# Softmax denominators: inversion rerouted from Vector-engine block transposes to a ScalarE evacuation, SBUF-to-SBUF DMAs and a short reciprocal

A Trainium2 kernel in raw Bass, reviewed for correctness before it was run.

## The reference

~~~python
import numpy as np
import jax
import jax.numpy as jnp
def _softmax(x, axis=-1):
    return jax.nn.softmax(x, axis=axis)
def _gelu(x):
    return jax.nn.gelu(x, approximate=True)
def _silu(x):
    return jax.nn.silu(x)
def _sigmoid(x):
    return jax.nn.sigmoid(x)
def _layernorm(x, axis=-1, eps=1e-05):
    m = jnp.mean(x, axis=axis, keepdims=True)
    v = jnp.var(x, axis=axis, keepdims=True)
    return (x - m) / jnp.sqrt(v + eps)
def _scatter_add(tgt, idx, src, axis=0):
    return tgt.at[idx].add(src)
def _segment_sum(src, seg, n):
    return jax.ops.segment_sum(src, seg, n)
kernel_name = 'mk_xattn_ffn_d1_seqx_r4_92d52c'
def setup_inputs(seed: int=0):
    np.random.seed(seed)
    _w = jnp.asarray
    def _rec_inputs():
        import jax
        import jax.numpy as jnp
        _rk = jax.random.key(seed)
        x = 7.22e-05 + 1 * jax.random.normal(jax.random.fold_in(_rk, 1), (16, 256, 512), jnp.float32)
        _lenS = 256 - jax.random.randint(jax.random.fold_in(_rk, 7), (16,), 0, max(1, 256 // 4) + 1, jnp.int32)
        _lenS2 = 256 - jax.random.randint(jax.random.fold_in(_rk, 8), (16,), 0, max(1, 256 // 4) + 1, jnp.int32)
        _ctx_2048P = jax.random.normal(jax.random.fold_in(_rk, 11), (16, 16, 512), jnp.float32)
        _ctx_2048c = jax.random.dirichlet(jax.random.fold_in(_rk, 511), 0.3 * jnp.ones((16,), jnp.float32), (16, 256))
        _ctx_2048t = jnp.einsum('bsk,bkd->bsd', _ctx_2048c, _ctx_2048P)
        _ctx_2048t = _ctx_2048t * jax.lax.rsqrt(jnp.mean(jnp.square(_ctx_2048t)) + 1e-12) * 0.953939
        ctx_2048 = 4.13588e-05 + 0.999923 * (_ctx_2048t + 0.3 * jax.random.normal(jax.random.fold_in(_rk, 611), (16, 256, 512), jnp.float32))
        return (x, ctx_2048)
    x, ctx_2048 = _rec_inputs()
    def _L0_xattn_setup():
        import jax, jax.numpy as jnp
        import numpy as np
        N_HEAD = 8
        key = jax.random.key(seed)
        k1, k2, k3 = jax.random.split(key, 3)
        b, d, m = (4, 256, 512)
        c, n = (256, 512)
        q = jax.random.normal(k1, (b, d, m), dtype=jnp.float32)
        k = jax.random.normal(k2, (d // d * b, d, n), dtype=jnp.float32).reshape(b, d, n)
        v = jax.random.normal(k3, (b, c, n), dtype=jnp.float32)
        return {'q': q, 'k': k, 'v': v}
    _L0_xattn_all = _L0_xattn_setup()
    _L0_xattn_in = {k: v for k, v in _L0_xattn_all.items() if k in ()}
    del _L0_xattn_all
    def _L0_ffn_setup():
        import jax, jax.numpy as jnp
        import numpy as np
        D_MODEL = 512
        D_FF = 2048
        def _act_quant(x):
            scale = 127.0 / jnp.clip(jnp.max(jnp.abs(x), axis=-1, keepdims=True), 1e-05)
            xq = jnp.clip(jnp.round(x * scale), -128.0, 127.0) / scale
            return x + jax.lax.stop_gradient(xq - x)
        def _weight_quant(w):
            scale = 1.0 / jnp.clip(jnp.mean(jnp.abs(w)), 1e-05)
            wq = jnp.clip(jnp.round(w * scale), -1.0, 1.0) / scale
            return w + jax.lax.stop_gradient(wq - w)
        def _bitlinear(x, w):
            return jnp.einsum('bsd,fd->bsf', _act_quant(x), _weight_quant(w))
        key = jax.random.key(seed)
        k_x, k_w1, k_w2 = jax.random.split(key, 3)
        x = jax.random.normal(k_x, (4, 1024, D_MODEL), dtype=jnp.float32)
        W1 = jax.random.normal(k_w1, (D_FF, D_MODEL), dtype=jnp.float32) / np.sqrt(D_MODEL)
        W2 = jax.random.normal(k_w2, (D_MODEL, D_FF), dtype=jnp.float32) / np.sqrt(D_FF)
        return {'x': x, 'W1': W1, 'W2': W2}
    _L0_ffn_all = _L0_ffn_setup()
    _L0_ffn_in = {k: v for k, v in _L0_ffn_all.items() if k in ('W1', 'W2')}
    del _L0_ffn_all
    return {'x': x, 'ctx_2048': ctx_2048, 'L0_ffn_W1': _L0_ffn_in['W1'], 'L0_ffn_W2': _L0_ffn_in['W2']}
def reference(x, ctx_2048, L0_ffn_W1, L0_ffn_W2):
    import jax
    import jax.numpy as jnp
    def _L0_xattn_ref(q, k, v):
        import jax, jax.numpy as jnp
        import numpy as np
        N_HEAD = 8
        b, d, m = q.shape
        c = v.shape[1]
        h = N_HEAD
        qh = q.reshape(b * h, d // h, m)
        kh = k.reshape(b * h, d // h, -1)
        vh = v.reshape(b * h, c // h, -1)
        scale = 1.0 / jnp.sqrt(jnp.asarray(d // h, dtype=q.dtype))
        qk = jnp.einsum('bdm,bdn->bmn', qh, kh) * scale
        sm = jax.nn.softmax(qk, axis=-1)
        ret = jnp.einsum('bmn,bcn->bcm', sm, vh)
        return ret.reshape(b, c, m)
    def _L0_ffn_ref(x, W1, W2):
        import jax, jax.numpy as jnp
        import numpy as np
        D_MODEL = 512
        D_FF = 2048
        def _act_quant(x):
            scale = 127.0 / jnp.clip(jnp.max(jnp.abs(x), axis=-1, keepdims=True), 1e-05)
            xq = jnp.clip(jnp.round(x * scale), -128.0, 127.0) / scale
            return x + jax.lax.stop_gradient(xq - x)
        def _weight_quant(w):
            scale = 1.0 / jnp.clip(jnp.mean(jnp.abs(w)), 1e-05)
            wq = jnp.clip(jnp.round(w * scale), -1.0, 1.0) / scale
            return w + jax.lax.stop_gradient(wq - w)
        def _bitlinear(x, w):
            return jnp.einsum('bsd,fd->bsf', _act_quant(x), _weight_quant(w))
        h = jax.nn.silu(_bitlinear(x, W1))
        return _bitlinear(h, W2)
    x = x + _L0_xattn_ref(_layernorm(x, axis=-1), ctx_2048, ctx_2048)
    x = x + _L0_ffn_ref(_layernorm(x, axis=-1), L0_ffn_W1, L0_ffn_W2)
    return x
_drawn_inputs = setup_inputs
def setup_inputs(seed=0):
    import zlib
    import numpy as np
    out = dict(_drawn_inputs(seed))
    spreads = {}
    factors = {}
    for name, (base, spread) in spreads.items():
        noise = np.random.default_rng([zlib.crc32(name.encode()), seed]).standard_normal(out[name].shape)
        drawn = base * np.exp(spread * noise) if base else spread * noise
        out[name] = jnp.asarray(drawn.astype(out[name].dtype))
    for name, factor in factors.items():
        out[name] = (out[name] * factor).astype(out[name].dtype)
    return out
~~~

## The kernel before

This version passed the check below.

Parts that the change does not touch are left out, as marked.

~~~python
import concourse.bass as bass
from concourse import mybir
from contextlib import ExitStack
from struct import pack, unpack
B, S, D = 16, 256, 512
HEADS = 8
DH = S // HEADS
F = 2048
P = 128
TILES = B * S // P
TH = P // DH
NC = D // P
UNITS = NC * TH
FC = F // D
FG = F // P
RING = 4
MXB = 3
STB = 2
STACK = 16 * 3
EPS = 1e-5
EARLY = 2
MINUS_ONES = unpack("f", pack("HH", 0xBC00, 0xBC00))[0]
OFFSET = 1536.0
MAGIC = 1.5 * 2.0 ** 23 + 0x6600
LEVELS = 127.0
SCALE = DH ** -0.5
Q_UP = 2.0
K_UP = 2.0 ** 13
PLAN = dict(
    key_squares=[-49],
    key_norm=[-47],
    stats_x=[-63],
    aggregate=[-58],
    rstd=[-55],
    xn=[-55],
    key_scale=[-44],
    kh=[-43],
    qh=[-47],
    kl=[-36],
    ql=[-45],
    maxima=[-23, -22, -21, -20, -20, -20, -18, -18, -17, -13, -13, -12, -11, -10, -10, -9],
    ct=[-7],
    ct_evac=[-7],
    ct_low=[-4],
    values=[17, 17, 18, 19],
    sums=[6, 7, 8, 9, 11, 12, 13, 13],
    denominators=[18, 18],
    invert=[20],
    attend=[24],
    residual=[21],
    norm2=[25],
    norm2b=[25],
    rstd2=[23],
    xn2=[23],
    absmax2=[25],
    scale2=[26],
    quantise=[24],
    xqt=[27],
    xqt_evac=[26],
    first=[28, 29, 31, 32],
    tanh=[28, 29, 31, 31],
    gate=[30, 31, 32, 32],
    hidden_max=[32, 32, 33, 33],
    hidden_scale=[33],
    hidden_quantise=[32, 37],
    ht=[35, 37],
    ht_evac=[35, 38],
    second=[37, 38, 40, 42],
    finish=[46],
    max_read=[-21, -20, -20, -18, -18, -18, -17, -16, -11, -9, -8, -8, -8, -7, -7, -7],
    key_scale_b=[-4],
    moments=[-54],
    moments2=[25],
    scale2_b=[26],
    invert_b=[22],
    invert_c=[23],
    hidden_scale_b=[33],
    hidden_scale_c=[34],
    hidden_scale_d=[34],
    rescale=[42],
    quantise_act=[33, 33],
    key_rsqrt=[-49],
    load=[-30],
    load_v=[43],
    stack_qh=[3],
    stack_kh=[2],
    stack_ql=[4],
    stack_kl=[5],
    xr=[50],
    crow=[30],
    store=[104],
)
SHIFT = {}
WEIGHTS = dict(
    load=[-89, -49, -15, 1, 19, 23, 39, 40],
    rows=[-93, -88, -70, 9],
    abs=[-92, -44, -43, -31, -9, -1, 11, 14],
    sum=[-28, 16],
    sum_pe=[-31, 15],
    quantise=[-32, -30, -15, -6, 17, 17, 18, 35],
    convert=[-27, -16, -6, 5, 18, 20, 21, 34],
)
ORDER = {
    'pool': ['rstd2', 'ql', 'rstd', 'key_rsqrt', 'xn2', 'quantise', 'hidden_quantise', 'xn',
        'residual', 'sums', 'finish'],
    'act': ['ct_evac', 'tanh', 'key_squares', 'rescale', 'kh', 'qh', 'xqt_evac', 'quantise_act',
        'ht_evac'],
    'dve': ['attend', 'scale2', 'invert_b', 'hidden_max', 'key_scale', 'moments', 'hidden_scale_c',
        'ct_low', 'invert_c', 'key_scale_b', 'norm2', 'aggregate', 'hidden_scale', 'norm2b',
        'moments2', 'hidden_scale_d', 'scale2_b', 'invert', 'max_read', 'absmax2', 'kl',
        'hidden_scale_b', 'gate', 'stats_x'],
    'pe': ['maxima', 'denominators', 'first', 'ht', 'values', 'key_norm', 'second', 'xqt', 'ct'],
    'sp': ['load', 'stack_kl', 'stack_ql', 'store', 'stack_kh', 'xr', 'load_v', 'stack_qh', 'crow'],
}
def position(step, n, tile):
    return UNITS * tile + PLAN[step][n] + SHIFT.get(step, {}).get(tile, NONE)[n]
NONE = [0] * UNITS
DUE = {}
for _step in PLAN:
    for _tile in reversed(range(TILES)):
        for _n in range(len(PLAN[_step])):
            DUE.setdefault((_step, position(_step, _n, _tile)), []).append((_tile, (_n,) if len(PLAN[_step]) > 1 else ()))
def due(slot, u, step):
    return [(tile - slot.b, n) for tile, n in DUE.get((step, UNITS * slot.b + u), ())]
class Slot:
    def __init__(self, b):
        self.b = b
    def has(self, off):
        return 0 <= self.b + off < TILES
    def at(self, per_tile, off, more):
        return per_tile * (self.b + off) + more
    def lap(self, off, each):
        return each * ((self.b + off) // RING + 1)
    def half(self, off):
        return 16 * ((self.b + off) // 2 + 1)
    def ring(self, off):
# ... lines 137 to 141 left out
def build(nc, x, ctx_in, values_t, w1t_in, w2t_in, out):
    f32 = mybir.dt.float32
    f16 = mybir.dt.float16
    ALU = mybir.AluOpType
    ACT = mybir.ActivationFunctionType
    AX = mybir.AxisListType
    x_t = x.rearrange("b (t p) d -> (b t) p d", p=P)
    xi_t = x.rearrange("b (t h j) d -> (b t) j h d", h=TH, j=DH)
    ci_t = ctx_in.rearrange("b (t h j) d -> (b t) j h d", h=TH, j=DH)
    o_t = out.rearrange("b (t p) d -> (b t) p d", p=P)
    stack = ExitStack()
    with stack:
        def sb(name, shape, dt):
            return stack.enter_context(nc.sbuf_tensor(name, shape, dt))
        def pb(name, shape, dt):
            return stack.enter_context(nc.psum_tensor(name, shape, dt))
        def sem(name):
            return stack.enter_context(nc.semaphore(name))
        xs = sb("xs", [P, RING, D], f32)
        xr = sb("xr", [P, 2, D], f32)
        cs = sb("cs", [P, RING, D], f32)
        xn = sb("xn", [P, 2, D], f32)
        qh = sb("qh", [P, 2, D], f16)
        ql = sb("ql", [P, 2, D], f16)
        kh = sb("kh", [P, 2, D], f16)
        kl = sb("kl", [P, 2, D], f16)
        ks = sb("ks", [P, RING, TH, D], f16)
        qs = sb("qs", [P, RING, TH, D], f16)
        squares = sb("squares", [P, D], f16)
        vt = sb("vt", [P, 2, NC, P], f32)
        probs = sb("probs", [P, NC, TH, D], f32)
        sums = sb("sums", [P, 2, TH, D], f32)
        dspread = sb("dspread", [P, D // DH, DH], f32)
        rspread = sb("rspread", [P, D // DH], f32)
        rden = sb("rden", [P, D], f32)
        att = sb("att", [P, 2, D], f32)
        xn2 = sb("xn2", [P, D], f32)
        xqt = sb("xqt", [P, NC, P], f16)
        late = sb("late", [P, 16 * D], f32)
        x1 = late[:, 0:RING * D].rearrange("p (r d) -> p r d", d=D)
        hu = late[:, RING * D:RING * D + F]
        xqm = late[:, 8 * D:10 * D].rearrange("p (r d) -> p r d", d=D)
        th = late[:, 10 * D:12 * D].rearrange("p (r d) -> p r d", d=D)
        ys = late[:, 12 * D:14 * D].rearrange("p (r d) -> p r d", d=D)
        hqt = late[:, 14 * D:16 * D].bitcast(f16).rearrange("p (g t) -> p g t", t=P)
# ... lines 187 to 189 left out
        mx = sb("mx", [P, RING, P], f32)
        crow = sb("crow", [UNITS, 2, 2, P], f16)
        bn1 = sb("bn1", [P, RING, 6], f32)
        mv1 = sb("mv1", [P, RING, 2], f32)
# ... lines 194 to 196 left out
        sm2 = sb("sm2", [P, RING, 8], f32)
        hmx = sb("hmx", [P, RING, FC], f32)
        sm3 = sb("sm3", [P, RING, 8], f32)
        wst = sb("wst", [P, 2, 12], f32)
# ... lines 201 to 204 left out
        NEGMU, VEPS, RSTD, KSUM, _, KCLAMP, INVK, ESC = range(8)
        AM, AMC, SQ, HZ = range(3, 7)
        HMAX, HS, HR, QS, FO = range(5)
# ... lines 208 to 212 left out
        bank_a = pb("bank_a", [P, D], f32)
        bank_b = pb("bank_b", [P, D], f32)
        x_loaded = [sem(f"x_loaded{r}") for r in range(RING)]
        c_loaded = [sem(f"c_loaded{r}") for r in range(RING)]
# ... lines 217 to 221 left out
        consts = sem("consts")
        consts0 = sem("consts0")
        minus_ones = sem("minus_ones")
        x_stats = sem("x_stats")
        x_aggregated = sem("x_aggregated")
        x_moments = sem("x_moments")
        k_exponent = sem("k_exponent")
        kl_done = sem("kl_done")
        x_rstd = sem("x_rstd")
        k_rsqrt = sem("k_rsqrt")
        xn_done = sem("xn_done")
        ql_done = sem("ql_done")
        dn_spread = sem("dn_spread")
        dn_inverted = sem("dn_inverted")
        rden_done = sem("rden_done")
        attended = sem("attended")
        x1_stats = sem("x1_stats")
        x1_aggregated = sem("x1_aggregated")
        x1_moments = sem("x1_moments")
        token_max = sem("token_max")
        token_clamped = sem("token_clamped")
        token_scale = sem("token_scale")
        token_step = sem("token_step")
        x1_done = sem("x1_done")
        x1_rstd = sem("x1_rstd")
        xn2_done = sem("xn2_done")
        xqm_done = sem("xqm_done")
# ... lines 249 to 285 left out
        WS = 4
# ... lines 287 to 291 left out
        def _(sp):
            def fetch(slot, off):
                r = slot.ring(off)
                t = slot.at(1, off, 0)
                wait(sp, kl_done, slot, 1, off - RING, 1)
                sp.dma_start(cs[:, r, :], ci_t[t, :, :, :]).then_inc(c_loaded[r], 16)
                wait(sp, xn_done, slot, 1, off - RING, 1)
                sp.dma_start(xs[:, r, :], xi_t[t, :, :, :]).then_inc(x_loaded[r], 16)
            def load(slot, off):
                if slot.b + off >= EARLY:
                    fetch(slot, off)
            def load_values(slot, off):
                k = slot.ring(off) % 2
                wait(sp, pv_done, slot, NC, off - 2, NC)
                sp.dma_start(vt[:, k, :, :], values_t[slot.at(1, off, 0), :, :, :]).then_inc(vt_loaded[k], 16)
            def stack_rows(slot, off, part, done, dst, groups, stacked):
                r, k = slot.ring(off), slot.ring(off) % 2
                wait(sp, st_done, slot, UNITS, off - RING, UNITS)
                wait(sp, done, slot, 1, off, 1)
                for g in groups:
                    sp.dma_start(dst[DH * g:DH * (g + 1), r, :, :], part[:, k, :]).then_inc(stacked[r], 16)
            def stack_qh(slot, off):
                stack_rows(slot, off, qh, qh_done, qs, (0, 1), q_stacked)
            def stack_kh(slot, off):
                stack_rows(slot, off, kh, kh_done, ks, (0, 2), k_stacked)
            def stack_ql(slot, off):
                stack_rows(slot, off, ql, ql_done, qs, (2,), q_stacked)
            def stack_kl(slot, off):
                stack_rows(slot, off, kl, kl_done, ks, (1,), k_stacked)
            def residual_rows(slot, off):
                k = slot.ring(off) % 2
                wait(sp, x1_done, slot, 1, off - 2, 1)
                sp.dma_start(xr[:, k, :], x_t[slot.at(1, off, 0), :, :]).then_inc(xr_loaded[k], 16)
            def maxima_rows(slot, off):
                r, k = slot.ring(off), slot.ring(off) % 2
                wait(sp, ct_low, slot, 1, off, 1)
                for a in range(2):
                    sp.dma_start(qs[3 * DH + a:3 * DH + a + 1, r, :, :].rearrange("o h m -> o (h m)"), crow[:, k, a, :]).then_inc(c_stacked[r], 16)
            def store(slot, off):
                k = slot.ring(off) % 2
                wait(sp, y_done, slot, 1, off, 1)
                sp.dma_start(o_t[slot.at(1, off, 0), :, :], ys[:, k, :]).then_inc(y_stored[k], 16)
            def weights_load(k, q):
                part = slice(q * F, (q + 1) * F)
                if k == 1:
                    sp.wait_ge(w_conv, q + 1)
                sp.dma_start(wraw[:, part], (w1t_in, w2t_in)[k][:, part]).then_inc(w_loaded[k][q], 16)
            weights = [(WEIGHTS["load"][NC * k + q], weights_load, k, q) for k in range(2) for q in range(NC)]
            def run(slot):
                steps = {"load": load, "load_v": load_values, "stack_qh": stack_qh, "stack_kh": stack_kh, "stack_ql": stack_ql,
                         "stack_kl": stack_kl, "xr": residual_rows, "crow": maxima_rows, "store": store}
                for u in range(UNITS):
                    for name in ORDER["sp"]:
                        for off, number in due(slot, u, name):
                            steps[name](slot, off, *number)
                    for at, step, *which in weights:
                        if at == UNITS * slot.b + u:
                            step(*which)
            for r in range(2):
                sp.sem_inc(y_stored[r], 16)
            for t in range(EARLY):
                fetch(Slot(t), 0)
            for b in range(-6, TILES + 8):
                run(Slot(b))
            for r in range(2):
                sp.wait_ge(y_stored[r], 16 * (TILES // 2 + 1))
        def users(*steps):
            order = sorted((position(step, n, t), ORDER["pe"].index(step), -t, n, step, done, per_tile * t + m)
                           for step, n, done, per_tile, m in steps for t in range(TILES))
            return {(step, n, -t): (before[5], before[6]) for before, (_, _, t, n, step, _, _) in zip(order, order[1:])}
        BANK_A = users(("key_norm", 0, key_clamped, 1, 1), ("ht", 0, ht_evac, 2, 1), ("ht", 1, ht_evac, 2, 2),
                       ("ct", 0, ct_low, 1, 1), ("xqt", 0, xqt_evac, 1, 1),
                       ("first", 1, gate_done, FC, 2), ("first", 3, gate_done, FC, 4))
        BANK_B = users(("denominators", 0, dn_spread, 1, 1), ("first", 0, gate_done, FC, 1), ("first", 2, gate_done, FC, 3),
                       ("second", 0, y_scaled, 1, 1))
        def bank_free(engine, users, slot, off, step, n=0):
            if (step, n, slot.b + off) in users:
                engine.wait_ge(*users[step, n, slot.b + off])
        @block.gpsimd
        def _(pool):
            pool.memset(idf[:, :], 0.0).then_inc(consts0, 1)
            pool.memset(idh[:, :], 0.0).then_inc(consts0, 1)
            pool.memset(ones[:, :], 1.0).then_inc(consts, 1)
            pool.memset(half[:, :], -0.5).then_inc(consts, 1)
            pool.memset(mx[:, :, :], 0.0).then_inc(consts, 1)
            pool.wait_ge(consts0, 2)
# ... lines 378 to 381 left out
            def rstd(slot, off):
                sm = sm1[:, slot.ring(off), :]
                wait(pool, x_moments, slot, 2, off, 2)
                pool.tensor_tensor(sm[:, RSTD:RSTD + 1], sm[:, VEPS:VEPS + 1], half[:, :], ALU.pow).then_inc(x_rstd, 1)
            def key_rsqrt(slot, off):
                sm = sm1[:, slot.ring(off), :]
                wait(pool, key_clamped, slot, 1, off, 1)
                pool.tensor_tensor(sm[:, INVK:INVK + 1], sm[:, KCLAMP:KCLAMP + 1], half[:, :], ALU.pow).then_inc(k_rsqrt, 1)
            def normalise(slot, off):
                r, k = slot.ring(off), slot.ring(off) % 2
# ... lines 392 to 396 left out
            def query_low(slot, off):
                k = slot.ring(off) % 2
                wait(pool, qh_done, slot, 1, off, 1)
                if slot.has(off - 2):
                    pool.wait_ge(q_stacked[slot.ring(off - 2)], slot.lap(off - 2, STACK))
                pool.tensor_tensor(ql[:, k, :], xn[:, k, :], qh[:, k, :], ALU.subtract).then_inc(ql_done, 1)
            def pair_sum(slot, off, n):
                pair, h = divmod(n, TH)
                if h == 0:
                    wait(pool, dn_done, slot, 2, off - 1, pair + 1)
                wait(pool, exp_done, slot, UNITS, off, TH * (2 * pair + 1) + h + 1)
                pool.tensor_tensor(sums[:, pair, h, :], probs[:, 2 * pair, h, :], probs[:, 2 * pair + 1, h, :],
                                   ALU.add).then_inc(sum_done, 1)
            def residual(slot, off):
                r = slot.ring(off)
                wait(pool, attended, slot, 1, off, 1)
                if slot.b + off == 0:
                    pool.wait_ge(w_conv, NC + 1)
                pool.wait_ge(xr_loaded[r % 2], slot.half(off))
                pool.tensor_tensor(x1[:, r, :], att[:, r % 2, :], xr[:, r % 2, :], ALU.add).then_inc(x1_done, 1)
            def rstd2(slot, off):
                sm = sm2[:, slot.ring(off), :]
                wait(pool, x1_moments, slot, 2, off, 2)
                pool.tensor_tensor(sm[:, RSTD:RSTD + 1], sm[:, VEPS:VEPS + 1], half[:, :], ALU.pow).then_inc(x1_rstd, 1)
            def normalise2(slot, off):
                r = slot.ring(off)
# ... lines 423 to 464 left out
        def _(act):
            def exp(slot, u):
# ... lines 467 to 470 left out
                if h == 0:
                    wait(act, pv_done, slot, NC, -1, c + 1)
                wait(act, sum_done, slot, 2 * TH, -1, TH * (c // 2) + h + 1)
                wait(act, st_done, slot, UNITS, 0, u + 1)
                act.activation(probs[:, c, h, :], st[slot.at(UNITS, 0, u) % STB][:, :], ACT.Exp, scale=sm1[:, r, ESC:ESC + 1]).then_inc(exp_done, 1)
            def key_squares(slot, off):
                r = slot.ring(off)
                act.wait_ge(c_loaded[r], slot.lap(off, 16))
                wait(act, sq_done, slot, 1, off, 0)
                act.activation(squares[:, :], cs[:, r, :], ACT.Square, accum_out=sm1[:, r, KSUM:KSUM + 1]).then_inc(sq_done, 1)
            def key_high(slot, off):
# ... lines 482 to 484 left out
                wait(act, k_rsqrt, slot, 1, off, 1)
                act.activation(kh[:, k, :], cs[:, r, :], ACT.Copy, scale=sm1[:, r, INVK:INVK + 1]).then_inc(kh_done, 1)
            def query_high(slot, off):
                k = slot.ring(off) % 2
                if slot.has(off - 2):
                    act.wait_ge(q_stacked[slot.ring(off - 2)], slot.lap(off - 2, STACK))
                wait(act, xn_done, slot, 1, off, 1)
                act.copy(qh[:, k, :], xn[:, k, :]).then_inc(qh_done, 1)
            def hidden_evac(slot, off, g):
                if slot.b + off == 0 and g == 0:
                    act.wait_ge(w_conv, 2 * NC)
                wait(act, ht_done, slot, 2, off, g + 1)
                act.activation(hqt[:, FG // 2 * g:FG // 2 * (g + 1), :], bank_a[:, :].bitcast(f16).rearrange("p (c t) -> p c t", t=P),
                               ACT.Copy, bias=-OFFSET).then_inc(ht_evac, 1)
            def hidden_quantise_act(slot, off, n):
                part = hu[:, (2 * n + 1) * D:(2 * n + 2) * D]
                wait(act, hidden_factor, slot, 1, off, 1)
                act.activation(part, part, ACT.Copy, bias=MAGIC, scale=sm3[:, slot.ring(off), QS:QS + 1]).then_inc(hqa_done, 1)
            def maxima_evac(slot, off):
                wait(act, ct_done, slot, 1, off, 1)
                if slot.has(off - 2):
                    act.wait_ge(c_stacked[slot.ring(off - 2)], slot.lap(off - 2, 32))
                act.copy(crow[:, slot.ring(off) % 2, 0, :], bank_a[0:UNITS, 0:P]).then_inc(ct_evac, 1)
            def tokens_evac(slot, off):
                wait(act, xqt_done, slot, 1, off, 1)
                act.activation(xqt[:, :, :], bank_a[:, 0:D // 2].bitcast(f16).rearrange("p (c t) -> p c t", t=P),
                               ACT.Copy, bias=-OFFSET).then_inc(xqt_evac, 1)
            def tanh(slot, off, fc):
                bank = (bank_b, bank_a)[fc % 2]
                wait(act, f1_done, slot, FC, off, fc + 1)
                wait(act, gate_done, slot, FC, off, fc - 1)
                if fc == 0:
                    wait(act, token_step, slot, 1, off, 1)
                act.activation(th[:, fc % 2, :], bank[:, :], ACT.Tanh,
                               scale=sm2[:, slot.ring(off), HZ:HZ + 1]).then_inc(tanh_done, 1)
            def rescale(slot, off):
                r, k = slot.ring(off), slot.ring(off) % 2
                wait(act, f2_done, slot, FC, off, FC)
                wait(act, out_factor, slot, 1, off, 1)
                act.wait_ge(y_stored[k], slot.half(off))
                act.activation(ys[:, k, :], bank_b[:, :], ACT.Copy, scale=sm3[:, r, FO:FO + 1]).then_inc(y_scaled, 1)
            def weights_abs(k, q):
                act.wait_ge(w_loaded[k][q], 16)
                if q + k:
                    act.wait_ge(w_abs, NC * k + q)
                act.activation(w2t[:, 0:NC, :], wraw[:, q * F:(q + 1) * F].rearrange("p (c d) -> p c d", d=D), ACT.Abs,
                               accum_out=wst[:, k, q:q + 1]).then_inc(w_abs, 1)
            def weights_convert(k, q):
                act.wait_ge(w_quant[k], 2 * q + 2)
                dst = w1t[:, q:q + 1, :].rearrange("p c f -> p (c f)") if k == 0 else w2t[:, NC * q:NC * (q + 1), :].rearrange("p g d -> p (g d)")
                act.activation(dst, low_half(wraw[:, q * F:(q + 1) * F]), ACT.Copy, bias=-OFFSET).then_inc(w_conv, 1)
            weights = ([(WEIGHTS["abs"][NC * k + q], weights_abs, k, q) for k in range(2) for q in range(NC)] +
                       [(WEIGHTS["convert"][NC * k + q], weights_convert, k, q) for k in range(2) for q in range(NC)])
            def run(slot):
                steps = {"ct_evac": maxima_evac, "key_squares": key_squares,
                         "kh": key_high, "qh": query_high, "ht_evac": hidden_evac,
                         "xqt_evac": tokens_evac, "tanh": tanh, "rescale": rescale,
                         "quantise_act": hidden_quantise_act}
                for u in range(UNITS):
                    if slot.has(0):
                        exp(slot, u)
                    for name in ORDER["act"]:
                        for off, number in due(slot, u, name):
                            steps[name](slot, off, *number)
                    for at, step, *which in weights:
                        if at == UNITS * slot.b + u:
                            step(*which)
            for b in range(-6, TILES + 8):
                run(Slot(b))
        @block.vector
        def _(dve):
            def stats_x(slot, off):
                r = slot.ring(off)
                dve.wait_ge(x_loaded[r], slot.lap(off, 16))
                dve.bn_stats(bn1[:, r, :], xs[:, r, :]).then_inc(x_stats, 1)
            def aggregate(slot, off):
                r = slot.ring(off)
                sm = sm1[:, r, :]
                wait(dve, x_stats, slot, 1, off, 1)
                dve.bn_aggr(mv1[:, r, :], bn1[:, r, :]).then_inc(x_aggregated, 1)
            def moments(slot, off):
                r = slot.ring(off)
                sm = sm1[:, r, :]
                wait(dve, x_aggregated, slot, 1, off, 1)
                dve.tensor_scalar(sm[:, NEGMU:NEGMU + 1], mv1[:, r, 0:1], -1.0, None, ALU.mult).then_inc(x_moments, 1)
                dve.tensor_scalar(sm[:, VEPS:VEPS + 1], mv1[:, r, 1:2], EPS, Q_UP ** -2, ALU.add, ALU.mult).then_inc(x_moments, 1)
            def key_scale(slot, off):
                sm = sm1[:, slot.ring(off), :]
                wait(dve, norm_done, slot, 1, off, 1)
                dve.tensor_scalar(sm[:, KCLAMP:KCLAMP + 1], bank_a[:, 0:1], 1e-30, K_UP ** -2, ALU.max, ALU.mult).then_inc(key_clamped, 1)
            def key_scale_b(slot, off):
                sm = sm1[:, slot.ring(off), :]
                wait(dve, key_clamped, slot, 1, off, 1)
# ... lines 578 to 580 left out
            def key_low(slot, off):
                r, k = slot.ring(off), slot.ring(off) % 2
                wait(dve, kh_done, slot, 1, off, 1)
                dve.scalar_tensor_tensor(out=kl[:, k, :], in0=cs[:, r, :], scalar=sm1[:, r, INVK:INVK + 1],
                                         in1=kh[:, k, :], op0=ALU.mult, op1=ALU.subtract).then_inc(kl_done, 1)
            def maximum(slot, off, m):
                c, h = divmod(m, TH)
                wait(dve, mx_done, slot, UNITS, off, m + 1)
                dve.reduce_max(mx[:, slot.ring(off), NC * h + c:NC * h + c + 1], mxp[slot.at(UNITS, off, m) % MXB][:, :], axis=AX.X).then_inc(max_done, 1)
            def maximum_low(slot, off):
                k = slot.ring(off) % 2
                wait(dve, ct_evac, slot, 1, off, 1)
                dve.tensor_tensor(crow[:, k, 1, :], bank_a[0:UNITS, 0:P], crow[:, k, 0, :], ALU.subtract).then_inc(ct_low, 1)
            def invert(slot, off):
                wait(dve, dn_done, slot, 2, off, 2)
                dve.transpose(dspread[:, :, :].rearrange("p a b -> p (a b)"), bank_b[:, :]).then_inc(dn_spread, 1)
            def invert_b(slot, off):
                wait(dve, dn_spread, slot, 1, off, 1)
                dve.reciprocal(rspread[:, :], dspread[:, :, 0]).then_inc(dn_inverted, 1)
            def invert_c(slot, off):
                wait(dve, dn_inverted, slot, 1, off, 1)
                dve.transpose(rden[:, :], rspread[:, :].unsqueeze(2).to_broadcast([P, D // DH, DH])).then_inc(rden_done, 1)
            def attend(slot, off):
                k = slot.ring(off) % 2
                wait(dve, pv_done, slot, NC, off, NC)
                wait(dve, rden_done, slot, 1, off, 1)
                dve.tensor_tensor(att[:, k, :], pv[:, :], rden[:, :], ALU.mult).then_inc(attended, 1)
            def norm2(slot, off):
                r = slot.ring(off)
                wait(dve, x1_done, slot, 1, off, 1)
                dve.bn_stats(bn2[:, r, :], x1[:, r, :]).then_inc(x1_stats, 1)
            def norm2b(slot, off):
                r = slot.ring(off)
                sm = sm2[:, r, :]
                wait(dve, x1_stats, slot, 1, off, 1)
                dve.bn_aggr(mv2[:, r, :], bn2[:, r, :]).then_inc(x1_aggregated, 1)
            def moments2(slot, off):
                r = slot.ring(off)
# ... lines 619 to 622 left out
            def absmax2(slot, off):
                sm = sm2[:, slot.ring(off), :]
                wait(dve, xn2_done, slot, 1, off, 1)
                dve.tensor_reduce(out=sm[:, AM:AM + 1], in_=xn2[:, :], axis=AX.X, op=ALU.max,
                                  apply_absolute_value=True).then_inc(token_max, 1)
            def scale2(slot, off):
                sm = sm2[:, slot.ring(off), :]
                wait(dve, token_max, slot, 1, off, 1)
                dve.tensor_scalar(sm[:, AMC:AMC + 1], sm[:, AM:AM + 1], 1e-5, 1.0 / LEVELS, ALU.max, ALU.mult).then_inc(token_clamped, 1)
            def scale2_b(slot, off):
                sm = sm2[:, slot.ring(off), :]
                wait(dve, token_clamped, slot, 1, off, 1)
                dve.reciprocal(sm[:, SQ:SQ + 1], sm[:, AMC:AMC + 1]).then_inc(token_scale, 1)
                dve.tensor_scalar(sm[:, HZ:HZ + 1], sm[:, AMC:AMC + 1], wst[:, 0, 8:9], None, ALU.mult).then_inc(token_step, 1)
            def gate(slot, off, fc):
                bank = (bank_b, bank_a)[fc % 2]
                w = slice(fc * D, (fc + 1) * D)
                if fc == 0:
                    wait(dve, ht_done, slot, 2, off - 1, 2)
                wait(dve, tanh_done, slot, FC, off, fc + 1)
                dve.scalar_tensor_tensor(out=hu[:, w], in0=th[:, fc % 2, :], scalar=1.0, in1=bank[:, :],
                                         op0=ALU.add, op1=ALU.mult).then_inc(gate_done, 1)
            def hidden_max(slot, off, fc):
                wait(dve, gate_done, slot, FC, off, fc + 1)
                dve.tensor_reduce(out=hmx[:, slot.ring(off), fc:fc + 1], in_=hu[:, fc * D:(fc + 1) * D], axis=AX.X, op=ALU.max,
                                  apply_absolute_value=True).then_inc(hidden_parts, 1)
            def hidden_scale(slot, off):
                r = slot.ring(off)
                sm = sm3[:, r, :]
                wait(dve, hidden_parts, slot, 4, off, 4)
                dve.tensor_reduce(out=sm[:, HMAX:HMAX + 1], in_=hmx[:, r, :], axis=AX.X, op=ALU.max).then_inc(hidden_peak, 1)
            def hidden_scale_b(slot, off):
# ... lines 655 to 658 left out
                dve.tensor_scalar(sm[:, HS:HS + 1], sm[:, HMAX:HMAX + 1], hz, 1e-5, ALU.mult, ALU.max).then_inc(hidden_clamped, 1)
            def hidden_scale_c(slot, off):
                sm = sm3[:, slot.ring(off), :]
                wait(dve, hidden_clamped, slot, 1, off, 1)
                dve.reciprocal(sm[:, HR:HR + 1], sm[:, HS:HS + 1]).then_inc(hidden_inverted, 1)
            def hidden_scale_d(slot, off):
                r = slot.ring(off)
# ... lines 666 to 670 left out
            def weights_scale(k):
# ... lines 672 to 676 left out
                dve.wait_ge(w_step, WS * k + 2)
                dve.reciprocal(w[:, 7:8], w[:, 6:7]).then_inc(w_step, 1)
                dve.tensor_scalar(w[:, 8:9], w[:, 6:7], (0.5, 1.0 / LEVELS)[k], None, ALU.mult).then_inc(w_step, 1)
            def weights_clamp(q):
# ... lines 681 to 684 left out
                dve.tensor_scalar(part, part, -1.0, MAGIC, ALU.max, ALU.add).then_inc(w_quant[1], 1)
            def weights_rows(k):
                rows = ks[3 * DH:P, k, :, :].rearrange("p h m -> p (h m)").bitcast(f32)
                dve.memset(rows, MINUS_ONES).then_inc(minus_ones, 1)
            weights = ([(WEIGHTS["rows"][k], weights_rows, k) for k in range(RING)] +
                       [(WEIGHTS["sum"][k], weights_scale, k) for k in range(2)] +
                       [(WEIGHTS["quantise"][NC + q], weights_clamp, q) for q in range(NC)])
            def run(slot):
                steps = {"max_read": maximum, "ct_low": maximum_low,
                         "hidden_scale": hidden_scale, "hidden_scale_b": hidden_scale_b,
                         "hidden_scale_c": hidden_scale_c, "hidden_scale_d": hidden_scale_d, "norm2b": norm2b,
                         "moments2": moments2, "absmax2": absmax2, "scale2": scale2, "scale2_b": scale2_b,
                         "gate": gate, "invert": invert, "invert_b": invert_b, "invert_c": invert_c,
                         "attend": attend, "norm2": norm2, "hidden_max": hidden_max, "key_scale": key_scale,
                         "key_scale_b": key_scale_b, "kl": key_low, "stats_x": stats_x, "aggregate": aggregate,
                         "moments": moments}
                for u in range(UNITS):
                    for name in ORDER["dve"]:
                        for off, number in due(slot, u, name):
                            steps[name](slot, off, *number)
                    for at, step, *which in weights:
                        if at == UNITS * slot.b + u:
                            step(*which)
            for b in range(-6, TILES + 8):
                run(Slot(b))
        @block.tensor
        def _(pe):
            pe.wait_ge(consts, 5)
            def scores(slot, u):
                c, h = divmod(u, TH)
                r = slot.ring(0)
                if u == 0:
# ... lines 717 to 719 left out
                wait(pe, exp_done, slot, UNITS, 0, u + 1 - STB)
                pe.matmul(st[slot.at(UNITS, 0, u) % STB][:, :], ks[0:3 * DH + 2, r, h, c * P:(c + 1) * P], qs[0:3 * DH + 2, r, h, :],
                          start=True, stop=True).then_inc(st_done, 1)
            def maxima(slot, off, m):
# ... lines 724 to 731 left out
            def values(slot, off, c):
                k = slot.ring(off) % 2
                wait(pe, exp_done, slot, UNITS, off, TH * (c + 1))
                if c == 0:
                    if slot.b + off == 0:
                        pe.wait_ge(w_step, 2 * WS)
                    pe.wait_ge(vt_loaded[k], slot.half(off))
                    wait(pe, attended, slot, 1, off - 1, 1)
                for h in range(TH):
                    last = pe.matmul(pv[DH * h:DH * (h + 1), :], vt[:, k, c, DH * h:DH * (h + 1)], probs[:, c, h, :],
                                     start=(c == 0), stop=(c == NC - 1), skip_group_check=True)
                last.then_inc(pv_done, 1)
            def denominators(slot, off, pair):
                wait(pe, sum_done, slot, 2 * TH, off, TH * (pair + 1))
                if pair == 0:
                    bank_free(pe, BANK_B, slot, off, "denominators", 0)
                for h in range(TH):
                    last = pe.matmul(bank_b[DH * h:DH * (h + 1), :], ones[:, 0:DH], sums[:, pair, h, :],
                                     start=(pair == 0), stop=(pair == 1), skip_group_check=True)
                last.then_inc(dn_done, 1)
            def hidden_transpose(slot, off, g):
                wait(pe, hq_done, slot, 2, off, g + 1)
# ... lines 754 to 778 left out
            def tokens_transpose(slot, off):
# ... lines 780 to 784 left out
                last.then_inc(xqt_done, 1)
            def first(slot, off, fc):
                bank, before = ((bank_b, BANK_B), (bank_a, BANK_A))[fc % 2]
                if fc == 0:
                    if slot.b + off == 0:
                        pe.wait_ge(w_conv, NC)
                    wait(pe, xqt_evac, slot, 1, off, 1)
                bank_free(pe, before, slot, off, "first", fc)
                for j in range(NC):
# ... lines 794 to 814 left out
def kernel(x, ctx_2048, L0_ffn_W1, L0_ffn_W2):
# ... lines 816 to 821 left out
    for name, a in (("x", x), ("ctx", ctx_2048), ("values_t", tiles.transpose(0, 3, 2, 1)),
# ... lines 823 to 825 left out
        args.append(nc.dram_tensor(name, arrays[name].shape, mybir.dt.from_np(arrays[name].dtype), kind="ExternalInput").ap())
    args.append(nc.dram_tensor("out", x.shape, mybir.dt.float32, kind="ExternalOutput").ap())
# ... lines 828 to 830 left out
~~~

## The change

The change takes the two 512-column block transposes off the Vector engine. ScalarE copies the denominators out of `bank_b`, one DMA spreads the four distinct head rows over 128 partitions, and the Vector engine inverts a [128, 16] block. A second DMA gathers the reciprocals into four rows, and a third repeats each row over its head's 32 partitions for `attend`. `bank_b` is now released as soon as ScalarE has copied it.

~~~diff
--- before.py
+++ after.py
@@ -44,9 +44,13 @@
     ct_low=[-4],
     values=[17, 17, 18, 19],
     sums=[6, 7, 8, 9, 11, 12, 13, 13],
     denominators=[18, 18],
-    invert=[20],
+    dn_evac=[20],
+    spread=[58],
+    invert=[22],
+    gather=[60],
+    repeat=[62],
     attend=[24],
     residual=[21],
     norm2=[25],
     norm2b=[25],
@@ -71,10 +75,8 @@
     key_scale_b=[-4],
     moments=[-54],
     moments2=[25],
     scale2_b=[26],
-    invert_b=[22],
-    invert_c=[23],
     hidden_scale_b=[33],
     hidden_scale_c=[34],
     hidden_scale_d=[34],
     rescale=[42],
@@ -102,16 +104,16 @@
 )
 ORDER = {
     'pool': ['rstd2', 'ql', 'rstd', 'key_rsqrt', 'xn2', 'quantise', 'hidden_quantise', 'xn',
         'residual', 'sums', 'finish'],
-    'act': ['ct_evac', 'tanh', 'key_squares', 'rescale', 'kh', 'qh', 'xqt_evac', 'quantise_act',
+    'act': ['dn_evac', 'ct_evac', 'tanh', 'key_squares', 'rescale', 'kh', 'qh', 'xqt_evac', 'quantise_act',
         'ht_evac'],
-    'dve': ['attend', 'scale2', 'invert_b', 'hidden_max', 'key_scale', 'moments', 'hidden_scale_c',
-        'ct_low', 'invert_c', 'key_scale_b', 'norm2', 'aggregate', 'hidden_scale', 'norm2b',
+    'dve': ['attend', 'scale2', 'hidden_max', 'key_scale', 'moments', 'hidden_scale_c',
+        'ct_low', 'key_scale_b', 'norm2', 'aggregate', 'hidden_scale', 'norm2b',
         'moments2', 'hidden_scale_d', 'scale2_b', 'invert', 'max_read', 'absmax2', 'kl',
         'hidden_scale_b', 'gate', 'stats_x'],
     'pe': ['maxima', 'denominators', 'first', 'ht', 'values', 'key_norm', 'second', 'xqt', 'ct'],
-    'sp': ['load', 'stack_kl', 'stack_ql', 'store', 'stack_kh', 'xr', 'load_v', 'stack_qh', 'crow'],
+    'sp': ['spread', 'gather', 'repeat', 'load', 'stack_kl', 'stack_ql', 'store', 'stack_kh', 'xr', 'load_v', 'stack_qh', 'crow'],
 }
 def position(step, n, tile):
     return UNITS * tile + PLAN[step][n] + SHIFT.get(step, {}).get(tile, NONE)[n]
 NONE = [0] * UNITS
@@ -170,9 +172,11 @@
         squares = sb("squares", [P, D], f16)
         vt = sb("vt", [P, 2, NC, P], f32)
         probs = sb("probs", [P, NC, TH, D], f32)
         sums = sb("sums", [P, 2, TH, D], f32)
-        dspread = sb("dspread", [P, D // DH, DH], f32)
+        dn_row = sb("dn_row", [P, D], f32)
+        rden_row = sb("rden_row", [TH, D], f32)
+        dspread = sb("dspread", [P, D // DH], f32)
         rspread = sb("rspread", [P, D // DH], f32)
         rden = sb("rden", [P, D], f32)
         att = sb("att", [P, 2, D], f32)
         xn2 = sb("xn2", [P, D], f32)
@@ -230,11 +234,13 @@
         x_rstd = sem("x_rstd")
         k_rsqrt = sem("k_rsqrt")
         xn_done = sem("xn_done")
         ql_done = sem("ql_done")
-        dn_spread = sem("dn_spread")
+        dn_evac = sem("dn_evac")
+        dn_spread = [sem(f"dn_spread{r}") for r in range(2)]
+        rden_rows = [sem(f"rden_rows{r}") for r in range(2)]
         dn_inverted = sem("dn_inverted")
-        rden_done = sem("rden_done")
+        rden_done = [sem(f"rden_done{r}") for r in range(2)]
         attended = sem("attended")
         x1_stats = sem("x1_stats")
         x1_aggregated = sem("x1_aggregated")
         x1_moments = sem("x1_moments")
@@ -326,8 +332,21 @@
                 r, k = slot.ring(off), slot.ring(off) % 2
                 wait(sp, ct_low, slot, 1, off, 1)
                 for a in range(2):
                     sp.dma_start(qs[3 * DH + a:3 * DH + a + 1, r, :, :].rearrange("o h m -> o (h m)"), crow[:, k, a, :]).then_inc(c_stacked[r], 16)
+            def spread_rows(slot, off):
+                k = slot.ring(off) % 2
+                wait(sp, dn_evac, slot, 1, off, 1)
+                sp.dma_start(dspread[:, :], dn_row[0:P:DH, :].rearrange("h (i j) -> h i j", i=DH)).then_inc(dn_spread[k], 16)
+            def gather_rows(slot, off):
+                k = slot.ring(off) % 2
+                wait(sp, dn_inverted, slot, 1, off, 1)
+                sp.dma_start(rden_row[:, :].rearrange("h (i j) -> h i j", i=DH), rspread[:, :]).then_inc(rden_rows[k], 16)
+            def repeat_rows(slot, off):
+                k = slot.ring(off) % 2
+                sp.wait_ge(rden_rows[k], slot.half(off))
+                wait(sp, attended, slot, 1, off - 1, 1)
+                sp.dma_start(rden[:, :], rden_row[:, :].unsqueeze(1).to_broadcast([TH, DH, D])).then_inc(rden_done[k], 16)
             def store(slot, off):
                 k = slot.ring(off) % 2
                 wait(sp, y_done, slot, 1, off, 1)
                 sp.dma_start(o_t[slot.at(1, off, 0), :, :], ys[:, k, :]).then_inc(y_stored[k], 16)
@@ -338,9 +357,10 @@
                 sp.dma_start(wraw[:, part], (w1t_in, w2t_in)[k][:, part]).then_inc(w_loaded[k][q], 16)
             weights = [(WEIGHTS["load"][NC * k + q], weights_load, k, q) for k in range(2) for q in range(NC)]
             def run(slot):
                 steps = {"load": load, "load_v": load_values, "stack_qh": stack_qh, "stack_kh": stack_kh, "stack_ql": stack_ql,
-                         "stack_kl": stack_kl, "xr": residual_rows, "crow": maxima_rows, "store": store}
+                         "stack_kl": stack_kl, "xr": residual_rows, "crow": maxima_rows, "store": store,
+                         "spread": spread_rows, "gather": gather_rows, "repeat": repeat_rows}
                 for u in range(UNITS):
                     for name in ORDER["sp"]:
                         for off, number in due(slot, u, name):
                             steps[name](slot, off, *number)
@@ -361,9 +381,9 @@
             return {(step, n, -t): (before[5], before[6]) for before, (_, _, t, n, step, _, _) in zip(order, order[1:])}
         BANK_A = users(("key_norm", 0, key_clamped, 1, 1), ("ht", 0, ht_evac, 2, 1), ("ht", 1, ht_evac, 2, 2),
                        ("ct", 0, ct_low, 1, 1), ("xqt", 0, xqt_evac, 1, 1),
                        ("first", 1, gate_done, FC, 2), ("first", 3, gate_done, FC, 4))
-        BANK_B = users(("denominators", 0, dn_spread, 1, 1), ("first", 0, gate_done, FC, 1), ("first", 2, gate_done, FC, 3),
+        BANK_B = users(("denominators", 0, dn_evac, 1, 1), ("first", 0, gate_done, FC, 1), ("first", 2, gate_done, FC, 3),
                        ("second", 0, y_scaled, 1, 1))
         def bank_free(engine, users, slot, off, step, n=0):
             if (step, n, slot.b + off) in users:
                 engine.wait_ge(*users[step, n, slot.b + off])
@@ -516,8 +536,14 @@
                 if fc == 0:
                     wait(act, token_step, slot, 1, off, 1)
                 act.activation(th[:, fc % 2, :], bank[:, :], ACT.Tanh,
                                scale=sm2[:, slot.ring(off), HZ:HZ + 1]).then_inc(tanh_done, 1)
+            def denominators_evac(slot, off):
+                k = slot.ring(off) % 2
+                if slot.has(off - 1):
+                    act.wait_ge(dn_spread[1 - k], slot.half(off - 1))
+                wait(act, dn_done, slot, 2, off, 2)
+                act.copy(dn_row[:, :], bank_b[:, :]).then_inc(dn_evac, 1)
             def rescale(slot, off):
                 r, k = slot.ring(off), slot.ring(off) % 2
                 wait(act, f2_done, slot, FC, off, FC)
                 wait(act, out_factor, slot, 1, off, 1)
@@ -538,9 +564,9 @@
             def run(slot):
                 steps = {"ct_evac": maxima_evac, "key_squares": key_squares,
                          "kh": key_high, "qh": query_high, "ht_evac": hidden_evac,
                          "xqt_evac": tokens_evac, "tanh": tanh, "rescale": rescale,
-                         "quantise_act": hidden_quantise_act}
+                         "quantise_act": hidden_quantise_act, "dn_evac": denominators_evac}
                 for u in range(UNITS):
                     if slot.has(0):
                         exp(slot, u)
                     for name in ORDER["act"]:
@@ -591,20 +617,17 @@
                 k = slot.ring(off) % 2
                 wait(dve, ct_evac, slot, 1, off, 1)
                 dve.tensor_tensor(crow[:, k, 1, :], bank_a[0:UNITS, 0:P], crow[:, k, 0, :], ALU.subtract).then_inc(ct_low, 1)
             def invert(slot, off):
-                wait(dve, dn_done, slot, 2, off, 2)
-                dve.transpose(dspread[:, :, :].rearrange("p a b -> p (a b)"), bank_b[:, :]).then_inc(dn_spread, 1)
-            def invert_b(slot, off):
-                wait(dve, dn_spread, slot, 1, off, 1)
-                dve.reciprocal(rspread[:, :], dspread[:, :, 0]).then_inc(dn_inverted, 1)
-            def invert_c(slot, off):
-                wait(dve, dn_inverted, slot, 1, off, 1)
-                dve.transpose(rden[:, :], rspread[:, :].unsqueeze(2).to_broadcast([P, D // DH, DH])).then_inc(rden_done, 1)
+                k = slot.ring(off) % 2
+                dve.wait_ge(dn_spread[k], slot.half(off))
+                if slot.has(off - 1):
+                    dve.wait_ge(rden_rows[1 - k], slot.half(off - 1))
+                dve.reciprocal(rspread[:, :], dspread[:, :]).then_inc(dn_inverted, 1)
             def attend(slot, off):
                 k = slot.ring(off) % 2
                 wait(dve, pv_done, slot, NC, off, NC)
-                wait(dve, rden_done, slot, 1, off, 1)
+                dve.wait_ge(rden_done[k], slot.half(off))
                 dve.tensor_tensor(att[:, k, :], pv[:, :], rden[:, :], ALU.mult).then_inc(attended, 1)
             def norm2(slot, off):
                 r = slot.ring(off)
                 wait(dve, x1_done, slot, 1, off, 1)
@@ -693,9 +716,9 @@
                 steps = {"max_read": maximum, "ct_low": maximum_low,
                          "hidden_scale": hidden_scale, "hidden_scale_b": hidden_scale_b,
                          "hidden_scale_c": hidden_scale_c, "hidden_scale_d": hidden_scale_d, "norm2b": norm2b,
                          "moments2": moments2, "absmax2": absmax2, "scale2": scale2, "scale2_b": scale2_b,
-                         "gate": gate, "invert": invert, "invert_b": invert_b, "invert_c": invert_c,
+                         "gate": gate, "invert": invert,
                          "attend": attend, "norm2": norm2, "hidden_max": hidden_max, "key_scale": key_scale,
                          "key_scale_b": key_scale_b, "kl": key_low, "stats_x": stats_x, "aggregate": aggregate,
                          "moments": moments}
                 for u in range(UNITS):
~~~

## The check

The check is the build for the chip, then a run in the instruction-level simulator with its race detector on. The run must end, and the outputs must be finite and agree with the reference within bounds. The ways it can end:

A. it passes
B. a data race: two accesses to the same memory (SBUF, PSUM or DRAM) that nothing orders, a PSUM bank conflict among them
C. a semaphore race: a wait that different increments can meet, or an increment or clear that is not ordered with a wait and can change what the wait sees
D. deadlock or hang: instructions wait on each other for ever, whether the build finds the cycle, the simulator stops, or the run times out
E. NaN or inf turns up in an output or on the way
F. wrong values: finite, but they differ from the reference by more than the check allows
G. a read of memory that was never written or still holds another tile's data, or an access out of bounds
H. the build refuses the kernel: no space, an operand or instruction that the hardware rules do not allow, or a check of the builder such as low-precision accumulation
I. the chip stops the program with an error

## The review, before the run

Constants: TILES = 32, UNITS = 16, DH = 32, TH = 4. Positions below are offsets from 16t.

**Deadlock (highest risk).** SP is an in-order queue, and DVE now waits on it at two more steps per tile. SP reaches `spread(t)` at 58, `gather(t)` at 60 and `repeat(t)` at 62.
- SP work ahead of 58 needs only early events. `crow(t+1)` at 46 needs `ct_low` at DVE 12. `stack_kl(t+3)` at 53 needs `kl` at DVE 12, and `stack_kh(t+3)` needs `kh` at ACT 5. `store(t-3)` at 56 needs Pool -2.
- `spread(t)` needs `dn_evac` at ACT 20. Ahead of it, `exp(t+1,4)` needs PE 20. PE 19 (`ht`) needs `key_clamped(t+4)` at DVE 20 and Pool 16. All of these precede `invert(t)` at DVE 22.
- `load_v(t+1)` at 59 needs `pv_done(t-1)`, at PE 3.
- The tightest spot is `crow(t+2)`, also at SP 62. It needs `ct_low(t+2)` at DVE 28, which follows `attend(t)` at 24, and `attend(t)` needs `repeat(t)`. With `crow` first this would be a cycle. `ORDER["sp"]` starts with `'spread', 'gather', 'repeat'`, so `repeat` goes first.
- `stats_x(t+5)` at DVE 17 needs load 50, which precedes 58.
- Pool `residual(t)` at 21 waits for `attended(t)`. In the same position `hidden_quantise` comes before it, and nothing that `attend(t)` needs lies later on Pool.
- `second(t-1, 0)` at PE 21 waits for `dn_evac(t)`, which needs PE only up to 20.

**Buffers reused across tiles.**
- `dn_row`: `dn_evac(t)` waits for `dn_spread[1 - k]` at `half(off - 1)`, so the previous read has landed.
- `dspread`: `spread(t)` has no direct wait on `invert(t-1)`. SP already waited for `dn_inverted(t-1)` in `gather(t-1)` at 44, so it is ordered.
- `rspread`: `invert(t)` waits for `rden_rows[1 - k]`.
- `rden_row`: `gather(t)` overwrites what `repeat(t-1)` reads. DVE waited for `rden_done(t-1)` in `attend(t-1)` at 8, before `invert(t)`, and `gather(t)` waits for that invert.
- `rden`: `repeat(t)` waits for `attended` of t-1.

**`bank_b`.** `BANK_B` now names `dn_evac`, count t+1, incremented once per tile by the copy that reads the bank. Denominators still wait for `gate_done`, so no DVE read overlaps the ACT read. PE no longer learns DVE's progress through `dn_spread`. The visible PSUM reuses have their own waits (`key_clamped`, `ct_low`, `gate_done`, `attended`).

**Semaphore counts.** Each parity semaphore rises by 16 per tile of that parity, and `half` gives 16·(t//2 + 1). `spread(t)`, `gather(t)` and `repeat(t)` each start only after their t-1 transfer has been waited for. Two DMAs therefore never fill one semaphore together. Tile 0 is guarded by `has(off - 1)` or by `wait`.

**Layout.** The ones matmul makes all 32 rows of a head equal, so rows 0, 32, 64 and 96 suffice.
- Spread gives `dspread[32h+i, j]` = d[h, 16i+j], and gather inverts that map exactly.
- Repeat gives `rden[32h+i, m]` = r[h, m], which matches the head blocks of `pv`.
- Every byte read is written first. The values are fp32 copies and reciprocals as before.

**Operands.** DMAs with unlike shapes already exist: `crow` moves [16, 128] into [1, 2048], and `stack_rows` moves [128, 512] into [32, 4, 512]. The zero-step dimension is on a source, which the Trainium skill's page "DMA: Bandwidth & Descriptors" permits. `dn_row[0:P:DH, :]` steps 32 partitions in dim 0. No later dimension steps partitions, and the one-row-step rule on the SBUF page is for compute engines. ScalarE may read PSUM.

**Space.** SBUF grows by about 2.1 KiB per partition, to roughly 204,000 bytes by estimate against about 212,992 usable. Five semaphores are added.

**Least trusted place:** the SP queue order around 58–62, then the partition-strided source of `spread`.

A 82%, B 4%, C 1%, D 5%, E 1%, F 2%, G 1%, H 4%, I 0%.

Forecast: A.

## The result

The version passed the check.

## An earlier try

An earlier version of this change deadlocked:

~~~text
DeadlockException: Deadlock detected!
simulate(): machine quiescent with 36 timeline(s) still parked — deadlock:
  core 0 I-108: parked on SemWait { wait: SyncWait { sync_type: semaphore, id: 136, ant_name: Some("dn_evac"), wait_mode: sem_ge_imm, wait_value: Some(1), wait_reg: None }, receive_overhead_ns: 0 }
  core 0 I-1208: parked on SemWait { wait: SyncWait { sync_type: semaphore, id: 175, ant_name: Some("exp_done"), wait_mode: sem_ge_imm, wait_value: Some(13), wait_reg: None }, receive_overhead_ns: 35 }
  core 0 I-1210: parked on DeviceAcquire { device: Engine { engine: Pool, component: WAIT_STAGE }, role: OTHER, parts: DeviceParts { mask: 65535, mode: 0 } }
  core 0 I-1212: parked on DeviceAcquire { device: Engine { engine: Pool, component: WAIT_STAGE }, role: OTHER, parts: DeviceParts { mask: 65535, mode: 0 } }
  core 0 I-1214: parked on DeviceAcquire { device: Engine { engine: Pool, component: WAIT_STAGE }, role: OTHER, parts: DeviceParts { mask: 65535, mode: 0 } }
  core 0 I-1216: parked on DeviceAcquire { device: Engine { engine: Pool, component: WAIT_STAGE }, role: OTHER, parts: DeviceParts { mask: 65535, mode: 0 } }
[cut]
~~~

From that version to this one:

~~~diff
--- before.py
+++ after.py
@@ -40,22 +40,22 @@
     ql=[-45],
     maxima=[-23, -22, -21, -20, -20, -20, -18, -18, -17, -13, -13, -12, -11, -10, -10, -9],
     ct=[-7],
     ct_evac=[-7],
     ct_low=[-4],
     values=[17, 17, 18, 19],
     sums=[6, 7, 8, 9, 11, 12, 13, 13],
     denominators=[18, 18],
     dn_evac=[20],
-    spread=[38],
-    invert=[23],
-    gather=[40],
-    repeat=[42],
+    spread=[58],
+    invert=[22],
+    gather=[60],
+    repeat=[62],
     attend=[24],
     residual=[21],
     norm2=[25],
     norm2b=[25],
     rstd2=[23],
     xn2=[23],
     absmax2=[25],
     scale2=[26],
     quantise=[24],
~~~

## Which parts matter

Each of these was run through the same check:

- the change without its part at lines 595 to 697 (from `wait(dve, dn_done, slot, 2, off, 2)`) of the kernel before: was refused by the build ("IndexError: too many indices for AP: access pattern is 2-dimensional, but 3 were indexed /   line 580, in build: @block.vector /   line 735, in _: run(Slot(b))")

## Why

Each engine is a queue in code order, so a step's position is 16·tile plus its `PLAN` offset. The riskiest place is SP: ACT and DVE now depend on three DMAs that share its queue with all the loads. The earlier try differs from this version only in `spread`, `invert`, `gather` and `repeat`, and it deadlocked.

**The earlier deadlock, tile 0.** On SP, `spread(0)` stood at 38. Behind it, at 39, stood `weights_load(1, 2)`, since `WEIGHTS["load"]` has 39 at index 6.

On ACT, `weights_abs(1, 2)` stands at 11 and waits with `act.wait_ge(w_loaded[k][q], 16)`. Behind it stand exp(0,12) at 12 and the copy that raises `dn_evac` at 20. So SP waits for ACT 20, and ACT 11 waits for SP 39.

The log agrees: one wait on `dn_evac` for 1, and one on `exp_done` for 13. In `pair_sum`, 13 is tile 0, pair 1, h = 0, and it needs exp(0,12). ACT's own parked line is cut, so its place is derived.

**Other cycles that 38 would have closed (not run).** `denominators(t)` at PE 18 follows values(t,0) at 17, which wait for `vt_loaded` from SP 43. `dn_evac(t)` also follows exp(t+1,0) at ACT 16. That needs the scores, and the scores read rows that `crow(t+1)` writes at SP 46. In steady state, exp(t+1,4) needs PE 20, behind `ht(t-1)` at PE 19, which needs `key_clamped(t+4)` at DVE 20. DVE 17 holds `stats_x(t+5)`, which needs the load at SP 50.

**Why 58, 60 and 62 hold.** All those SP steps (39, 43, 46, 50), and the last weight load at 40, which ACT 14 waits for, now come before `spread(t)`. The steps that SP meets between 50 and 62 wait only for work that precedes `attend(t)`. The upper edge is `crow(t+2)`, also at SP 62. It waits for `ct_low(t+2)` at DVE 28, behind `attend(t)` at 24, which waits for `repeat(t)`. The list starting `'spread', 'gather', 'repeat'` issues `repeat` first. `repeat` at 63, or `crow` earlier in that list, would close a cycle by the same count (not run).

**Single buffers.**
- `dn_row`: `act.wait_ge(dn_spread[1 - k], slot.half(off - 1))` holds the next copy until the spread has read it. The order also follows without it: `invert(t-1)` waited for that spread ahead of `attend(t-1)`, and values(t,0) wait for `attended` of t−1 ahead of denominators(t), whose `dn_done` the copy waits for (removing the wait was not run).
- `dspread`: SP already waited for `dn_inverted` of t−1 in `gather(t-1)` at 44.
- `rspread`: `dve.wait_ge(rden_rows[1 - k], slot.half(off - 1))` covers the gather's read.
- `rden_row`: `attend(t-1)` waited for `rden_done` before `invert(t)`, and `gather(t)` waits for that invert.
- `rden`: `wait(sp, attended, slot, 1, off - 1, 1)`.

**Counts.** Each parity semaphore rises by 16 per tile of its parity, against `half` = 16·(t//2 + 1). Each transfer of a kind is waited for before the next is issued.

**`bank_b`.** Its next user waits for `dn_evac`, raised by the copy that reads the bank.

**Values.** `dspread[32h+i, j]` holds column 16i+j of head h. The gather inverts that map, and the repeat fills each head's 32 partitions.

The run with lines 595 to 697 left unchanged only failed to build, because old code indexed a two-dimensional `dspread` with three indices. It shows that the parts belong together and says nothing about any single wait. The earlier try also had `invert` at 23. That 22 against 23 matters was not run; the cycle above does not use it. Waits in lines left out are taken as unchanged.

## On a chip

The skill's DMA page says that the partition comes from dim 0 of an SBUF-side pattern, but it reports no measurement of a dim 0 that steps 32 partitions, as `dn_row[0:P:DH, :]` does, so that addressing remains to be seen on a chip. The same page gives about 2 µs of fixed cost per DMA, and this change puts three in a row before `attend`. Nothing shown measures the effect on run time.

## The review in hindsight

The forecast was right. The deciding step was to count SP's queue against the other engines in both directions: `stats_x(t+5)` "needs load 50, which precedes 58" gives the lower edge, and `crow(t+2)` at 62 with `ORDER["sp"]` gives the upper. The earlier deadlock bears out that this was the place to distrust.

One gap is real but harmless. For what `dn_evac(t)` itself needs from SP, the review did not name `load_v(t)` at 43, `crow(t+1)` as a supplier of the scores at 46, or the last weight loads at 39 and 40. The weight load at 39, wanted by ACT at 11, is what fits the earlier try's log. All of these lie below 50, so the bound the review did use covers them.

## What to carry to other kernels

When a DMA that waits for compute goes into a shared in-order queue, list everything the awaited work still needs from that same queue, one-off startup loads included, and place the DMA behind all of it. Then list what stands ahead of the DMA and check that none of it waits for work behind the DMA's own consumer. The result is a window of places to consider; cycles that do not pass through this queue need their own check. Where two steps share a position, the tie-break list is part of the proof.
